# A change to a kernel

A Trainium2 kernel in Tile. Each change is traced through the code before it is run; then its result is given, and at the end why.

## The inputs

The reference program's inputs, by name, type and shape:

~~~text
x: float32 [4096, 256]
adj: int32 [4096, 4096]
L0_gnn_W1: float32 [8, 256, 32]
L0_gnn_a1: float32 [8, 64]
L0_gnn_W2: float32 [8, 256, 32]
L0_gnn_a2: float32 [8, 64]
L1_gnn_w_qkv: float32 [256, 768]
L1_gnn_w_proj: float32 [256, 256]
L1_gnn_b_proj: float32 [256]
L1_gnn_w1: float32 [256, 1024]
L1_gnn_b1: float32 [1024]
L1_gnn_w2: float32 [1024, 256]
L1_gnn_b2: float32 [256]
L1_gnn_g1: float32 [256]
L1_gnn_be1: float32 [256]
L1_gnn_g2: float32 [256]
L1_gnn_be2: float32 [256]
~~~

## The kernel

This version passes the check below. Parts that the changes do not touch are left out, as marked.

~~~python
from contextlib import ExitStack
import concourse.bass as bass
import concourse.tile as tile
from concourse import mybir
from concourse.masks import make_identity
from concourse._compat import with_exitstack
F32 = mybir.dt.float32
BF = mybir.dt.bfloat16
F16 = mybir.dt.float16
F8 = mybir.dt.float8e4
# ... lines 11 to 16 stand in the diff
PSUM = bass.MemoryType.PSUM
DRAM = bass.MemoryType.DRAM
P = 128
BIG = 2.0**100
LRELU = 0.2
LN_EPS = 1e-5
@with_exitstack
def general_layers(
    ctx: ExitStack,
    tc: tile.TileContext,
    x: bass.AP,
    adj: bass.AP,
# ... lines 29 to 44 left out
):
    nc = tc.nc
    N, D = x.shape
    H, _, O = gat_w1.shape
    F = w1.shape[1]
    NT = N // P
    DC = D // P
    FC = F // P
    NB = 512
    NNB = N // NB
    TB = NB // P
    MC = 8
    NMC = NT // MC
    HC = P // O
# ... lines 59 to 61 left out
    const = ctx.enter_context(tc.tile_pool(name="const", bufs=1))
# ... lines 63 to 69 left out
    ident = const.tile([P, P], BF, name="ident")
# ... lines 71 to 73 left out
    KR = 2 * H + 1
# ... lines 75 to 86 left out
    with tc.tile_pool(name="ps_x", bufs=4, space=PSUM) as ps_x:
        for q in range(NT // 4):
# ... lines 89 to 92 left out
            for c in range(DC):
                pt = ps_x.tile([P, NB], F32, name="pt")
# ... lines 95 to 104 left out
    def to_rows(dst, cols, k, ps_pool):
        for q in range(NT // 8):
            pr = ps_pool.tile([KR, 8, P], BF, name="pr", tag="turn")
# ... lines 108 to 128 left out
    def row_peaks(peak, t, v, score, ps_pool, pool):
        part = pool.tile([P, H, NNB], F32, name="part")
        for w in range(NNB):
            cols = slice(w * NB, (w + 1) * NB)
            for hp in range(H // 2):
                ps = ps_pool.tile([P, 2, NB], F32, name="ps_peak")
# ... lines 135 to 140 left out
    def shift_rows(peak, tops, ps_pool, pool):
        cols = pool.tile([P, NT, KR], BF, name="shift_cols")
# ... lines 143 to 170 left out
    def gat_layer(src_t, dst_t, w, a, first):
        with ExitStack() as layer:
            prep = layer.enter_context(tc.tile_pool(name="prep", bufs=1))
            w_ext = prep.tile([P, DC, D + 2 * H], F32, name="w_ext")
# ... lines 175 to 199 left out
            with ExitStack() as scope:
                rows = scope.enter_context(tc.tile_pool(name="rows", bufs=3))
                work = scope.enter_context(tc.tile_pool(name="peak_work", bufs=2))
                once = scope.enter_context(tc.tile_pool(name="peak_once", bufs=1))
                ps_t = scope.enter_context(tc.tile_pool(name="ps_t", bufs=2, space=PSUM))
# ... lines 205 to 229 left out
                stage = None
                for t in range(NT):
                    v = load_rows(rows, t, first)
                    if first:
                        if t % 2 == 0:
                            stage = work.tile([P, NT, 2 * P], BF, name="stage")
                        for q in range(NT // 8):
                            pt = ps_t.tile([P, 8, P], BF, name="pv", tag="turn")
                            for m in range(8):
                                mt = 8 * q + m
# ... lines 240 to 243 left out
                        if t % 2 == 1:
                            at = t // 2 % 2 * 2 * P
# ... lines 246 to 255 left out
            vals = layer.enter_context(tc.tile_pool(name="vals", bufs=1))
            biases = layer.enter_context(tc.tile_pool(name="biases", bufs=5))
            work = layer.enter_context(tc.tile_pool(name="gat_work", bufs=2))
            tail = layer.enter_context(tc.tile_pool(name="gat_tail", bufs=1))
            ps_s = layer.enter_context(tc.tile_pool(name="ps_s", bufs=2, space=PSUM))
            ps_a = layer.enter_context(tc.tile_pool(name="ps_a", bufs=2, space=PSUM))
            ps_m = layer.enter_context(tc.tile_pool(name="ps_m", bufs=2, space=PSUM))
            v_sb = new_values(vals, "v_sb")
            for t in range(NT):
                pv = ps_m.tile([P, NB], F32, name="misc")
# ... lines 266 to 287 left out
            for nb in range(NNB):
                cols = slice(nb * NB, (nb + 1) * NB)
# ... lines 290 to 294 left out
                for c in range(DC):
                    num = tail.tile([P, NB], F32, name="num")
                    den = tail.tile([P, NB], F32, name="den")
                    for hp in range(c * HC // 2, (c + 1) * HC // 2):
                        slope = work.tile([P, 2, NB], F32, name="slope")
                        for j in range(2):
                            h = 2 * hp + j
                            pr = ps_m.tile([P, NB], F32, name="misc")
# ... lines 303 to 314 left out
                        for mt in range(NT):
                            ps = ps_s.tile([P, 2, NB], F32, name="ps")
# ... lines 317 to 383 left out
    wts = ctx.enter_context(tc.tile_pool(name="wts", bufs=1))
    vals = ctx.enter_context(tc.tile_pool(name="t_vals", bufs=1))
    ln = ctx.enter_context(tc.tile_pool(name="ln", bufs=1))
# ... lines 387 to 391 left out
    g1_sb = by_feature(g1, DC, "g1_sb")
    be1_sb = by_feature(be1, DC, "be1_sb")
# ... lines 394 to 399 left out
    wp_sb = wts.tile([P, DC, D], F32, name="wp_sb")
# ... lines 401 to 438 left out
    with tc.tile_pool(name="qkv_w", bufs=1) as qkv_w, tc.tile_pool(
        name="ps_q", bufs=4, space=PSUM
    ) as ps_q:
        wq_sb = qkv_w.tile([P, DC, 3 * D], F32, name="wq_sb")
        nc.sync.dma_start(wq_sb, w_qkv.rearrange("(c p) e -> p c e", p=P))
        for nb in range(NNB):
            cols = slice(nb * NB, (nb + 1) * NB)
# ... lines 446 to 462 left out
            for t in range(TB):
                pv = ps_q.tile([P, NB], F32, name="misc")
# ... lines 465 to 475 left out
    with ExitStack() as scope:
        rows = scope.enter_context(tc.tile_pool(name="t_rows", bufs=3))
        work = scope.enter_context(tc.tile_pool(name="t_peak_work", bufs=2))
        once = scope.enter_context(tc.tile_pool(name="t_peak_once", bufs=1))
        ps_p = scope.enter_context(tc.tile_pool(name="t_ps_p", bufs=3, space=PSUM))
        ps_t = scope.enter_context(tc.tile_pool(name="t_ps_t", bufs=2, space=PSUM))
# ... lines 482 to 498 left out
    work = ctx.enter_context(tc.tile_pool(name="t_work", bufs=2))
    tail = ctx.enter_context(tc.tile_pool(name="t_tail", bufs=1))
    ps_s = ctx.enter_context(tc.tile_pool(name="t_ps_s", bufs=2, space=PSUM))
    ps_a = ctx.enter_context(tc.tile_pool(name="t_ps_a", bufs=2, space=PSUM))
    ps_m = ctx.enter_context(tc.tile_pool(name="t_ps_m", bufs=2, space=PSUM))
    for nb in range(NNB):
        cols = slice(nb * NB, (nb + 1) * NB)
# ... lines 506 to 509 left out
        for c in range(DC):
            den = ln.tile([P, NB], F32, name="t_den", tag="dev")
            for hp in range(c * HC // 2, (c + 1) * HC // 2):
                av = ps_a.tile([P, NB], F32, name="av")
                for mt in range(NT):
                    ps = ps_s.tile([P, 2, NB], F32, name="ps")
# ... lines 516 to 560 left out
        HB = NB // 2
        for u in range(2):
# ... lines 563 to 576 left out
            for t in range(HB // P):
                at = u * HB + t * P
# ... lines 579 to 604 left out
class Checks:
    def __init__(self, nc, pool, n):
        self.nc = nc
        self.ok = pool.tile([P, n], F32, name="checks")
        nc.vector.memset(self.ok, 1.0)
        self.n = 0
    def column(self, rows=P):
        self.n += 1
        return self.ok[:rows, self.n - 1 : self.n]
    def below(self, pool, values, bound):
        top = pool.tile([P, 1], F32, name="check_top", tag="check_top")
        self.nc.vector.tensor_reduce(
            top, values, AX.X, ALU.max, apply_absolute_value=True
        )
        self.nc.vector.tensor_scalar(self.column(), top, bound, None, op0=ALU.is_le)
    def above(self, pool, values, bound):
        low = pool.tile([values.shape[0], 1], F32, name="check_low", tag="check_low")
        self.nc.vector.tensor_reduce(low, values, AX.X, ALU.min)
        self.nc.vector.tensor_scalar(
            self.column(values.shape[0]), low, bound, None, op0=ALU.is_ge
# ... lines 625 to 631 stand in the diff
    def __init__(self, nc, blocks, tiles):
        self.nc, self.blocks, self.tiles = nc, blocks, tiles
    def load(self, to, at, cols=slice(None)):
        end = at + to.shape[1]
        for block, start, n in zip(self.blocks, block_starts(self.tiles), self.tiles):
            a, b = max(at, start), min(end, start + n)
            if a < b:
                self.nc.sync.dma_start(
                    to[:, a - at : b - at, :],
                    block[(a - start) * P : (b - start) * P, cols].rearrange(
# ... lines 642 to 645 left out
def graph_attention(
    ctx: ExitStack,
    tc: tile.TileContext,
    adj: bass.AP,
    rows,
    mask_d,
    weights,
    checks: Checks,
):
    nc = tc.nc
    N = adj.shape[0]
    H, D, O = weights[0][0].shape
    DC = D // P
    NT = N // P
    NL = len(weights)
    STARTS = [block_starts(tiles) for tiles in TILES]
    BT = max(max(tiles) for tiles in TILES)
# ... lines 663 to 670 stand in the diff
    BW = 6 * VW
    dram = ctx.enter_context(tc.tile_pool(name="g_dram", bufs=1, space=DRAM))
# ... lines 673 to 681 stand in the diff
    ps = ctx.enter_context(tc.tile_pool(name="g_ps", bufs=1, space=PSUM))
    ident = keep.tile([P, P], BF, name="g_ident")
# ... lines 684 to 692 stand in the diff
    once = keep.tile([P, P], F8, name="g_once")
    nc.scalar.activation(once, ident, AF.Identity, saturate=False)
# ... lines 695 to 748 stand in the diff
                w[:, c * P : (c + 1) * P, :].rearrange("h p o -> p h o"),
            )
        a_sb = rows_p.tile([P, H, 2, O], F32, name="g_rows")
        nc.sync.dma_start(
            a_sb.rearrange("p h s o -> p (h s o)"), spread(a, [[0, P], [1, H * 2 * O]])
        )
        wa = rows_p.tile([P, H, O], F32, name="g_rows")
        for c in range(DC):
            for s in range(2):
                nc.vector.tensor_tensor(
                    wa,
                    L.w_ext[:, c, 0:D].rearrange("p (h o) -> p h o", o=O),
                    a_sb[:, :, s, :],
                    op=ALU.mult,
                )
                nc.vector.tensor_reduce(
                    L.w_ext[:, c, D + s * H : D + (s + 1) * H], wa, AX.X, ALU.add
                )
        L.negd = keep.tile([P, NT, H], F32, name=f"g_negd{l}")
        L.r = keep.tile([P, NT, H], F32, name=f"g_r{l}")
        L.tops = keep.tile([P, NT], F32, name=f"g_tops{l}")
        L.ft = {}
        layers.append(L)
    def features(l, q):
        L = layers[l]
        x_nat = rows_p.tile([P, G, D], F32, name="g_rows")
# ... lines 775 to 781 stand in the diff
                )
# ... lines 783 to 789 stand in the diff
                L.w_ext[:, c, D : D + H],
                L.ft[q][:, c, :],
                start=(c == 0),
                stop=(c == DC - 1),
            )
        sr = rows_p.tile([H, HB], F32, name="g_rows")
        nc.scalar.copy(sr, pr[:H, :])
# ... lines 797 to 803 stand in the diff
                L.ft[q][:, c, t * P : (t + 1) * P],
                L.w_ext[:, c, :],
                start=(c == 0),
                stop=(c == DC - 1),
            )
        at = G * q + t
        nc.vector.tensor_scalar(
            L.negd[:, at, :], pv[:, D + H : D + 2 * H], -1.0, None, op0=ALU.mult
        )
        nc.scalar.activation(L.r[:, at, :], pv[:, D : D + H], AF.Exp, scale=LRELU - 1.0)
        nc.vector.tensor_reduce(
            L.tops[:, at : at + 1], pv[:, :D], AX.X, ALU.max, apply_absolute_value=True
        )
        prod = some.tile([P, H, 2, V1], F32, name="g_prod")
        big = some.tile([P, 2, H], F32, name="g_big")
        for i in range(2):
            nc.scalar.activation(big[:, i, :], L.negd[:, at, :], AF.Exp, scale=(-1.0, -LRELU)[i])
            nc.vector.tensor_scalar(prod[:, :, i, O], big[:, i, :], UP, None, op0=ALU.mult)
        nc.vector.tensor_tensor(
            prod[:, :, :, :O],
            pv[:, :D].rearrange("p (h o) -> p h o", o=O).unsqueeze(2).to_broadcast([P, H, 2, O]),
            prod[:, :, :, O : O + 1].to_broadcast([P, H, 2, O]),
            op=ALU.mult,
        )
# ... lines 828 to 834 stand in the diff
            (L.tops, VALUE_MAX),
            (L.negd.rearrange("p t h -> p (t h)"), DST_MAX),
# ... lines 837 to 850 stand in the diff
            later.pop(0)()
    def s_fetch(l, nb, p):
        s_b = s_p.tile([P, 2, W], F32, name="s_b")
        first, n = STARTS[l][nb] * P, TILES[l][nb] * P
        for j in range(2):
# ... lines 856 to 881 stand in the diff
        first = STARTS[l][nb]
        at = slice(first, first + n)
        cols = slice(2 * p * O, (2 * p + 2) * O)
        held = {}
# ... lines 886 to 888 left out
        def block(name, last):
            return ep.tile([P, BT, 2, last], F32, name=name)[:, :n]
        def step_load():
            held["x"] = block("e_x", O)
            rows[l].load(held["x"].rearrange("p t j o -> p t (j o)"), first, cols)
        def step_sum():
            y = block("e_y", V1)
            halves = ev[0][:, : 2 * n]
            nc.vector.tensor_tensor(
                halves[:, :, :VW], halves[:, :, :VW], halves[:, :, VW:], op=ALU.add
# ... lines 899 to 901 left out
            for j in range(2):
                over = broad[:, :, 0, j * V1 : (j + 1) * V1]
                nc.vector.tensor_tensor(y[:, :, j, :], over, sums[j][1], op=ALU.subtract)
            nc.vector.tensor_tensor(
                y, y, L.r[:, at, 2 * p : 2 * p + 2].unsqueeze(3).to_broadcast(wide), op=ALU.mult
            )
            for j in range(2):
                nc.vector.tensor_tensor(y[:, :, j, :], y[:, :, j, :], sums[j][0], op=ALU.add)
            held["y"] = y
        def step_divide():
            y = held["y"]
# ... lines 913 to 927 stand in the diff
            nc.sync.dma_start(
                rows[l + 1].blocks[nb][:, cols].rearrange("(t p) d -> p t d", p=P),
                held["ex"].rearrange("p t j o -> p t (j o)"),
            )
        later.extend([step_load, step_sum, step_divide, step_out])
    groups = [
        (l, nb, p, g)
        for l in range(NL)
        for nb in range(len(TILES[l]))
        for p in range(H // 2)
        for g in range(NG)
    ]
# ... lines 940 to 1019 stand in the diff
            banks = -(-2 * tiles // 3)
            acc = [ps.tile([P, 512], F32, name=f"bank{k}") for k in range(banks)]
            place = []
            for n in range(tiles):
# ... lines 1024 to 1026 left out
                spots.append((k, BW if k < banks - 1 else 2 * VW * (2 * tiles - 3 * k) + (n - k) * VW))
                place.append(spots)
            until = [max(n for n in range(tiles) for k, _ in place[n] if k == b) for b in range(banks)]
            opened = set()
        if g == NG - 1:
            ev = (
                ep.tile([P, 2 * BT, 2 * VW], F32, name="ev_broad"),
# ... lines 1034 to 1040 stand in the diff
                over = heads.rearrange("p j (k v) -> p k j v", k=2)[:, :, :, V1:]
                (k_m, o_m), (k_0, o_0), (k_1, o_1) = place[n]
                todo = [
                    (k_0, acc[k_0][:, o_0 : o_0 + 2 * VW], s_of_m[0], heads[:, 0, :]),
                    (k_1, acc[k_1][:, o_1 : o_1 + VW], s_of_m[1], heads[:, 1, :VW]),
                    (k_1, acc[k_1][:, o_1 : o_1 + VW], s_of_m[1], heads[:, 1, VW:]),
                    (
                        k_m,
                        acc[k_m][:, o_m : o_m + 2 * VW].rearrange(
                            "p (k j v) -> p k j v", k=2, j=2
                        ),
                        masks[l, nb][g][:, w, m, at],
# ... lines 1053 to 1061 stand in the diff
                for k in range(banks):
                    if until[k] == n:
                        a, b = 3 * k, min(3 * k + 3, 2 * tiles)
                        nc.scalar.copy(
                            ev[0][:, a:b].rearrange("p s v -> p (s v)"),
                            acc[k][:, : (b - a) * 2 * VW],
                        )
                        a, b = k, k + 1 if k < banks - 1 else tiles
                        start_at = BW if k < banks - 1 else 2 * VW * (2 * tiles - 3 * k)
                        nc.scalar.copy(
# ... lines 1072 to 1084 stand in the diff
@with_exitstack
def unshifted_transformer(
    ctx: ExitStack,
    tc: tile.TileContext,
    rows,
    mask_d,
    w_qkv: bass.AP,
    w_proj: bass.AP,
# ... lines 1093 to 1103 left out
):
    nc = tc.nc
    N, D = out.shape
    DC = D // P
    F = w1.shape[1]
    FC = F // P
    NT = N // P
    NB = 512
    NNB = N // NB
    TB = NB // P
    MC = 8
    HC = 4
    O = P // HC
    SCALE = O**-0.5
    QI = HC * NB // P
# ... lines 1119 to 1124 left out
    wts = ctx.enter_context(tc.tile_pool(name="u_wts", bufs=1))
# ... lines 1126 to 1130 left out
    g1_sb = by_feature(g1, DC, "u_g1")
    be1_sb = by_feature(be1, DC, "u_be1")
# ... lines 1133 to 1166 left out
    def turned(res, gamma, beta, ln, ps_pool):
        hn = ln.tile([P, DC, NB], F32, name="ln_cols")
        for c in range(DC):
            pt = ps_pool.tile([P, NB], F32, name="misc")
            for t in range(TB):
                nc.tensor.transpose(
                    pt[:, t * P : (t + 1) * P], res[:, t, c * P : (c + 1) * P], ident_f
                )
            nc.scalar.activation(
                hn[:, c, :],
                pt,
                AF.Identity,
                bias=beta[:, c : c + 1],
                scale=gamma[:, c : c + 1],
            )
# ... lines 1182 to 1189 stand in the diff
                nc.sync.dma_start(
# ... lines 1191 to 1200 stand in the diff
            def ready(nb):
                xs = some.tile([P, TB, D], F32, name="u_x")
# ... lines 1203 to 1218 stand in the diff
                            nc.tensor.matmul(
                                pq,
                                wq_sb[:, k, i * D + c * P : i * D + (c + 1) * P],
                                hn[:, k, :],
# ... lines 1223 to 1225 left out
                        nc.scalar.copy(halves[:, 0, c, :], pq)
                        nc.vector.tensor_tensor(
                            halves[:, 1, c, :], pq, halves[:, 0, c, :], op=ALU.subtract
                        )
                    for kind in range(2):
                        nc.sync.dma_start(
# ... lines 1232 to 1239 stand in the diff
                        nc.tensor.matmul(
                            pv[:, :D],
                            hn[:, k, t * P : (t + 1) * P],
                            wq_sb[:, k, 2 * D : 3 * D],
                            start=(k == 0),
# ... lines 1245 to 1270 stand in the diff
            ps = ps_s.tile([P, 2, NB], F32, name="u_ps")
            for j in range(2):
                h = c * HC + 2 * u + j
                nc.tensor.matmul(
                    ps[:, j, :],
                    k_st[:, h, mt * P : (mt + 1) * P],
                    q_st[:, h, :],
# ... lines 1278 to 1280 left out
            nc.scalar.activation(ps, ps, AF.Exp, scale=SCALE)
            e = work.tile([P, 2, NB], F32, name="u_e")
            nc.vector.scalar_tensor_tensor(e, mask, 0.0, ps, op0=ALU.not_equal, op1=ALU.mult)
            return e
        def four(to, lefts, es, start, stop):
# ... lines 1286 to 1309 left out
        def quad_end(nb, c):
            at = nb * DC + c
            cols = slice(nb * NB, (nb + 1) * NB)
# ... lines 1313 to 1318 left out
            def step_invert():
                inv = tail.tile([P, QI], F32, name="u_inv")
                nc.vector.reciprocal(inv, dens[:, at, :])
                nc.sync.dma_start(spread(inv_d[at], [[QI, P], [1, QI]]), inv)
            def step_spread():
                wide = tail.tile([P, NB], F32, name="u_wide")
                for j in range(HC):
                    nc.sync.dma_start(
                        wide[j * O : (j + 1) * O, :],
                        spread(inv_d[at, j : j + 1, :], [[0, O], [1, NB]]),
                    )
                sums_of["wide"] = wide
            def step_out():
                num = sums_of.pop((nb, c))
                nc.vector.tensor_tensor(num, num, sums_of["wide"], op=ALU.mult)
                nc.sync.dma_start(att_d[c, :, cols], num)
            later.extend([step_load, step_invert, step_spread, step_out])
# ... lines 1336 to 1344 stand in the diff
            if i < len(units):
                nb, c, mt = units[i]
                if c == DC - 1 and mt % MC == 2 and nb + 1 < NNB:
                    if mt < MC:
                        load_queries(nb + 1)
                    load_chunk(nb + 1, mt // MC)
                es_of[i] = [weights(*units[i], 0)]
            if 0 <= i - 2 < len(units):
                weigh(*units[i - 2], es_of[i - 2])
            if i < len(units):
                es_of[i].append(weights(*units[i], 1))
                if i % 2 == 1:
                    both_of[i] = []
                    for u in range(HC // 2):
                        both = work.tile([P, 2, NB], F32, name="u_both", bufs=6)
                        nc.gpsimd.tensor_tensor(both, es_of[i - 1][u], es_of[i][u], op=ALU.add)
                        both_of[i].append(both)
            if i >= 5 and i % 2 == 1:
                total(*units[i - 4], both_of.pop(i - 4))
            if i % 2 == 0 and later:
                later.pop(0)()
        while later:
# ... lines 1367 to 1383 stand in the diff
        nc.sync.dma_start(w2_sb, w2.rearrange("(c p) e -> p c e", p=P))
        inside = big.tile(list(dens.shape), F32, name="u_inside")
        nc.vector.tensor_scalar(inside, dens, DEN_MIN, DEN_MAX, op0=ALU.max, op1=ALU.min)
        nc.vector.tensor_tensor(inside, inside, dens, op=ALU.is_equal)
        nc.vector.tensor_reduce(checks.column(), inside, AX.XY, ALU.min)
# ... lines 1389 to 1412 left out
        for nb in range(NNB):
# ... lines 1414 to 1432 left out
            for t in range(TB):
                at = t * P
# ... lines 1435 to 1460 left out
):
    nc = tc.nc
    N, D = x.shape
    flags = ctx.enter_context(tc.tile_pool(name="flags", bufs=1))
    count = flags.tile([1, 1], I32, name="unsafe")
    with ExitStack() as scope:
        dram = scope.enter_context(tc.tile_pool(name="layers_d", bufs=1, space=DRAM))
        rows = [Rows(nc, [x], [N // P])]
        for l, tiles in enumerate(TILES):
            blocks = [
# ... lines 1471 to 1473 left out
        mask_d = [
            dram.tile([N // 512, P, 4 * 512], U8, name=f"mask{i}") for i in range(N // 512)
        ]
        some = scope.enter_context(tc.tile_pool(name="checks_p", bufs=1))
        checks = Checks(nc, some, 64)
        graph_attention(tc, adj, rows, mask_d, [(gat_w1, gat_a1), (gat_w2, gat_a2)], checks)
        unshifted_transformer(tc, rows[2], mask_d, *rest, checks)
        held = some.tile([P, 1], F32, name="held")
# ... lines 1482 to 1484 left out
        with tc.tile_pool(name="ps_held", bufs=1, space=PSUM) as ps_h:
# ... lines 1486 to 1497 left out
def kernel(**inputs):
# ... lines 1499 to 1505 left out
    for name in _INS:
        a = _np.ascontiguousarray(inputs[name])
        arrays[f"in_{name}_dram"] = a
        args.append(
            nc.dram_tensor(
# ... lines 1511 to 1513 left out
    for i, (shape, dtype) in enumerate(_OUTS):
        dt = _mybir.dt.from_np(_np.dtype(dtype))
        args.append(nc.dram_tensor(f"out_{i}_dram", shape, dt, kind="ExternalOutput").ap())
# ... lines 1517 to 1521 left out
~~~

## The check

Each version is built for the chip and then run in the instruction-level simulator with its race detector on. The run must end, and the outputs must be finite and agree with the reference within bounds. A version can fail by a data race, a semaphore race, a deadlock, NaN or inf, wrong values, a read of memory that it has not written, or a refusal by the build. The simulator fills memory that was never written with NaN and refuses most reads of bytes that still belong to an earlier tile. Tile gives a tile its slot at its first write; tiles of one tag take their slots in the order in which the code first writes them, while other ready work may be reordered; a deadlock over slots is found when the kernel is built.

## Change 1, to the kernel above

~~~diff
--- before.py
+++ after.py
@@ -11,6 +11,7 @@
 I32 = mybir.dt.int32
 I8 = mybir.dt.int8
 U8 = mybir.dt.uint8
+U16 = mybir.dt.uint16
 AF = mybir.ActivationFunctionType
 ALU = mybir.AluOpType
 AX = mybir.AxisListType
@@ -625,7 +626,7 @@
         )
 def spread(src, ap):
     return bass.AP(tensor=src.tensor, offset=src.offset, ap=ap)
-TILES = ((4, 4, 8, 8, 8), (8, 8, 8, 8))
+TILES = ((8, 8, 8, 8), (8, 8, 8, 8))
 def block_starts(tiles):
     return [sum(tiles[:i]) for i in range(len(tiles))]
 class Rows:
@@ -663,8 +664,8 @@
     W = BT * P
     HB = 512
     NW = W // HB
-    MC = 8
     G = 4
+    PER = HB // P
     NG = NT // G
     V1 = O + 1
     VW = 2 * V1
@@ -673,9 +674,9 @@
     s_d = [dram.tile([H, N], F32, name=f"s_d{l}") for l in range(NL)]
     keep = ctx.enter_context(tc.tile_pool(name="g_keep", bufs=1))
     some = ctx.enter_context(tc.tile_pool(name="g_some", bufs=2))
-    mask_p = ctx.enter_context(tc.tile_pool(name="g_mask", bufs=11))
+    mask_p = ctx.enter_context(tc.tile_pool(name="g_mask", bufs=10))
     stage_p = ctx.enter_context(tc.tile_pool(name="g_stage", bufs=2))
-    rows_p = ctx.enter_context(tc.tile_pool(name="g_rows", bufs=3))
+    rows_p = ctx.enter_context(tc.tile_pool(name="g_rows", bufs=2))
     t_p = ctx.enter_context(tc.tile_pool(name="g_t", bufs=3))
     s_p = ctx.enter_context(tc.tile_pool(name="g_s", bufs=2))
     ep = ctx.enter_context(tc.tile_pool(name="g_ep", bufs=1))
@@ -684,9 +685,15 @@
     make_identity(nc, ident)
     ident_f = keep.tile([P, P], F32, name="g_ident_f")
     make_identity(nc, ident_f)
+    ident_h = keep.tile([P, P], F16, name="g_ident_h")
+    nc.vector.tensor_copy(ident_h, ident)
     vst = [keep.tile([P, G, H, 2 * VW], F16, name=f"vst{q}") for q in range(NG)]
     def turn_bank(shape, dtype):
         return ps.tile(shape, dtype, name="turn", tag="turn", bufs=2)
+    spare = []
+    def spare_bank():
+        spare.append(0)
+        return ps.tile([P, 512], F32, name=f"bank{(len(spare) - 1) % 6}")
     tiny = keep.tile([P, 2], F16, name="g_tiny")
     nc.vector.memset(tiny, 2.0**-10)
     nc.vector.tensor_scalar(tiny, tiny, 2.0**-10, None, op0=ALU.mult)
@@ -695,54 +702,73 @@
     pt = turn_bank([P, HB], F32)
     nc.tensor.matmul(pt[:, 0:2], once, tiny, start=True, stop=True)
     nc.vector.tensor_scalar(checks.column(), pt[:, 0:1], 2.0**-20, None, op0=ALU.is_equal)
+    bits = keep.tile([P, P], F16, name="g_bits")
+    seen = keep.tile([P, 3], F32, name="g_seen")
+    for at, pattern in ((0, 0x38), (32, 0x8000), (64, 0x3880), (96, 0x80)):
+        nc.vector.memset(bits[at : at + 32].bitcast(U16), pattern)
+    pt = turn_bank([P, P], F16)
+    nc.tensor.transpose(pt, bits, ident_h)
+    for k, pattern in enumerate((0x38, 0x8000, 0x3880)):
+        nc.vector.tensor_scalar(
+            seen[:, k : k + 1], pt[:, 32 * k : 32 * k + 1].bitcast(U16), float(pattern), None,
+            op0=ALU.is_equal,
+        )
+    nc.vector.tensor_reduce(checks.column(), seen, AX.X, ALU.min)
     masks = {}
-    def mask_loads(w, k, t):
-        r = rows_p.tile([P, MC * P], I32, name="g_rows")
-        at = w * HB + t * P
-        nc.sync.dma_start(r, adj[at : at + P, k * MC * P : (k + 1) * MC * P])
-        return r
-    staged = {}
-    def mask_turn(w, k, t, r):
-        if t == 0:
-            if w == 0:
-                staged[0] = mask_p.tile([P, 2, G, HB], F8, name="mask")
-                views = [staged[0][:, i : i + 1] for i in range(2)]
-                masks.setdefault((0, 0), []).extend(views)
-            else:
-                staged[0] = stage_p.tile([P, 2, G, HB], F8, name="stage")
-        v = rows_p.tile([P, MC, P], BF, name="adj_bf", bufs=2)
+    loaded, clipped, built = {}, {}, {}
+    def mask_load(nb, c, i):
+        r = rows_p.tile([P, 2, G * P], I32, name="g_adj", bufs=3)
+        at = STARTS[0][nb] * P + i * 2 * P
+        nc.sync.dma_start(
+            r,
+            adj[at : at + 2 * P, c * G * P : (c + 1) * G * P].rearrange("(k r) m -> k r m", r=2),
+        )
+        loaded[nb, c, i] = r
+    def mask_clip(nb, c, i):
+        v = rows_p.tile([P, G * P, 2], F8, name="adj_8", bufs=4)
         nc.vector.tensor_scalar(
-            v.rearrange("p m s -> p (m s)"), r, 1.0, -(2.0**-30), op0=ALU.min, op1=ALU.max
-        )
-        pt = turn_bank([P, MC, P], BF)
-        for m in range(MC):
-            nc.tensor.transpose(pt[:, m, :], v[:, m, :], ident)
-        nc.scalar.activation(
-            staged[0].rearrange("p i g n -> p (i g) n")[:, :, t * P : (t + 1) * P],
-            pt,
-            AF.Identity,
+            v.rearrange("p m r -> p r m"),
+            loaded.pop((nb, c, i)),
+            1.0,
+            -(2.0**-30),
+            op0=ALU.min,
+            op1=ALU.max,
             saturate=False,
         )
-        if t == HB // P - 1:
+        clipped[nb, c, i] = v.rearrange("p m r -> p (m r)").bitcast(F16)
+        load_ahead(1)
+    def mask_turn(nb, c, i):
+        if i == 0:
+            pool, name = (mask_p, "mask") if nb == 0 else (stage_p, "stage")
+            built[nb, c] = pool.tile([P, NW, G, HB], F8, name=name)
+            if nb == 0:
+                masks.setdefault((0, 0), []).append(built[nb, c])
+        v = clipped.pop((nb, c, i))
+        pt = turn_bank([P, G, P], F16)
+        for m in range(G):
+            nc.tensor.transpose(pt[:, m, :], v[:, m * P : (m + 1) * P], ident_h)
+        to = built[nb, c][:, i // 2].bitcast(U16)
+        nc.scalar.activation(to[:, :, i % 2 * P : (i % 2 + 1) * P], pt.bitcast(U16), AF.Copy)
+        if i % 2 == 1:
+            w = STARTS[0][nb] // PER + i // 2
             nc.sync.dma_start(
-                mask_d[w][2 * k : 2 * k + 2].rearrange("c p n -> p c n"),
-                staged[0].rearrange("p i g n -> p i (g n)").bitcast(U8),
+                mask_d[w][c], built[nb, c][:, i // 2].rearrange("p g n -> p (g n)").bitcast(U8)
             )
     def mask_fetch(l, nb, c):
         b = mask_p.tile([P, NW, G, HB], F8, name="mask")
-        first = STARTS[l][nb] * P // HB
-        n = TILES[l][nb] * P // HB
-        for i in range(n):
+        first = STARTS[l][nb] // PER
+        for i in range(NW):
             nc.sync.dma_start(
                 b[:, i].rearrange("p g n -> p (g n)").bitcast(U8), mask_d[first + i][c]
             )
-        masks.setdefault((l, nb), []).append(b[:, :n])
+        masks.setdefault((l, nb), []).append(b)
     class Layer:
         pass
     layers = []
-    for l, (w, a) in enumerate(weights):
+    def weights_of(l):
+        w, a = weights[l]
         L = Layer()
-        L.w_ext = keep.tile([P, DC, D + 2 * H], F32, name=f"g_w_ext{l}")
+        L.w_ext = keep.tile([P, DC, D + 2 * H], F32, name="g_w_ext")
         for c in range(DC):
             nc.sync.dma_start(
                 L.w_ext[:, c, 0:D].rearrange("p (h o) -> p h o", o=O),
@@ -775,7 +801,7 @@
         rows[l].load(x_nat, G * q)
         L.ft[q] = stage_p.tile([P, DC, HB], F32, name="g_ft", tag="stage")
         for c in range(DC):
-            pt = turn_bank([P, HB], F32)
+            pt = spare_bank()
             for t in range(G):
                 nc.tensor.transpose(
                     pt[:, t * P : (t + 1) * P], x_nat[:, t, c * P : (c + 1) * P], ident_f
@@ -783,7 +809,7 @@
             nc.scalar.copy(L.ft[q][:, c, :], pt)
     def term_rows(l, q):
         L = layers[l]
-        pr = turn_bank([P, HB], F32)
+        pr = spare_bank()
         for c in range(DC):
             nc.tensor.matmul(
                 pr[:H, :],
@@ -797,7 +823,7 @@
         nc.sync.dma_start(s_d[l][:, q * HB : (q + 1) * HB], sr)
     def values(l, q, t):
         L = layers[l]
-        pv = turn_bank([P, 512], F32)
+        pv = spare_bank()
         for c in range(DC):
             nc.tensor.matmul(
                 pv[:, : D + 2 * H],
@@ -828,7 +854,7 @@
         part = prod.rearrange("p h i v -> p h (i v)")
         halves = vst[q][:, t].rearrange("p h (k v) -> p h k v", k=2)
         nc.scalar.copy(halves[:, :, 0, :], part)
-        nc.vector.tensor_tensor(halves[:, :, 1, :], part, halves[:, :, 0, :], op=ALU.subtract)
+        nc.gpsimd.tensor_tensor(halves[:, :, 1, :], part, halves[:, :, 0, :], op=ALU.subtract)
     def check_values(l):
         L = layers[l]
         for values_, bound in (
@@ -837,14 +863,6 @@
             (L.r.rearrange("p t h -> p (t h)"), R_MAX),
         ):
             checks.below(some, values_, bound)
-    def preparation(l, q):
-        steps = [lambda: (term_rows(l, q), values(l, q, 0))]
-        steps += [lambda t=t: values(l, q, t) for t in range(1, G)]
-        if q + 1 < NG:
-            steps.insert(0, lambda: features(l, q + 1))
-        else:
-            steps.append(lambda: check_values(l))
-        return steps
     later = []
     def take(n=1):
         for _ in range(min(n, len(later))):
@@ -856,26 +874,27 @@
             row = s_d[l][2 * p + j : 2 * p + j + 1, first : first + n]
             nc.sync.dma_start(s_b[:, j, :n], spread(row, [[0, P], [1, n]]))
         return s_b
-    def compare(l, nb, p, g, s_b):
-        L = layers[l]
-        nw = TILES[l][nb] * P // HB
-        t8 = t_p.tile([P, 2, NW, G, HB], F8, name="t8")
-        for i in range(G):
-            mt = g * G + i
+    def compare(i):
+        l, nb, p, g = groups[i]
+        L, s_b = layers[l], s_of[l, nb, p]
+        t8 = s8[i] = t_p.tile([P, 2, NW, G, HB], F8, name="t8")
+        def step(k):
+            mt = g * G + k
             for j in range(2):
-                to = t8[:, j, :nw, i, :]
-                s = s_b[:, j, : nw * HB].rearrange("p (w n) -> p w n", n=HB)
+                to = t8[:, j, :, k, :]
+                s = s_b[:, j, :].rearrange("p (w n) -> p w n", n=HB)
                 negd = L.negd[:, mt, 2 * p + j : 2 * p + j + 1]
-                if j == 1 or mt % MC == MC - 1:
+                if j == 1 or mt % 8 == 7:
                     nc.scalar.activation(to.bitcast(I8), s, AF.Sign, bias=negd, scale=-1.0)
                 else:
                     nc.vector.tensor_scalar(to, s, negd, None, op0=ALU.is_ge, saturate=False)
-        both = t8[:, :, :nw].rearrange("p j w g n -> p j (w g n)").bitcast(I32)
-        mask = masks[l, nb][g].rearrange("p w g n -> p (w g n)").bitcast(I32)
-        nc.vector.tensor_tensor(
-            both, both, mask.unsqueeze(1).to_broadcast(list(both.shape)), op=ALU.bitwise_and
-        )
-        return t8
+        def mask():
+            both = t8.rearrange("p j w g n -> p j (w g n)").bitcast(I32)
+            m32 = masks[l, nb][g].rearrange("p w g n -> p (w g n)").bitcast(I32)
+            nc.vector.tensor_tensor(
+                both, both, m32.unsqueeze(1).to_broadcast(list(both.shape)), op=ALU.bitwise_and
+            )
+        return [lambda k=k: step(k) for k in range(G)] + [mask]
     def pair_end(l, nb, p, ev):
         L = layers[l]
         n = TILES[l][nb]
@@ -913,15 +932,15 @@
             checks.above(ep, y[:, :, :, O].rearrange("p t j -> p (t j)"), GAT_DEN_MIN)
             inv = ep.tile([P, BT, 2], F32, name="e_inv")[:, :n]
             nc.vector.reciprocal(inv, y[:, :, :, O])
-            z = block("e_z", O)
+            z = y[:, :, :, :O]
             nc.vector.tensor_tensor(
-                z, y[:, :, :, :O], inv.unsqueeze(3).to_broadcast([P, n, 2, O]), op=ALU.mult
+                z, z, inv.unsqueeze(3).to_broadcast([P, n, 2, O]), op=ALU.mult
             )
             ex = block("e_ex", O)
             nc.scalar.activation(ex, z, AF.Exp)
             held["z"], held["ex"] = z, ex
         def step_out():
-            z, ex, x = (held[k].rearrange("p t j o -> p (t j o)") for k in ("z", "ex", "x"))
+            z, ex, x = (held[k].rearrange("p t j o -> p (t j) o") for k in ("z", "ex", "x"))
             nc.vector.tensor_scalar(ex, ex, 1.0, -1.0, op0=ALU.min, op1=ALU.add)
             nc.vector.scalar_tensor_tensor(ex, z, 0.0, ex, op0=ALU.max, op1=ALU.add)
             nc.vector.tensor_tensor(ex, ex, x, op=ALU.add)
@@ -940,80 +959,80 @@
     per_block = H // 2 * NG
     turns = {}
     for nb in range(1, len(TILES[0])):
-        first, n = STARTS[0][nb] * P // HB, TILES[0][nb] * P // HB
-        units = [
-            (first + i, k, t) for k in range(NT // MC) for i in range(n) for t in range(HB // P)
-        ]
-        since, until = (NG, 3 * NG) if nb == 1 else (0, 3 * NG + 3)
+        units = [(nb, c, k) for c in range(NG) for k in range(2 * NW)]
+        since = (nb - 1) * per_block + (NG if nb == 1 else 0)
+        until = nb * per_block - 4
         for u, unit in enumerate(units):
-            at = (nb - 1) * per_block + since + u * (until - since) // len(units)
-            turns.setdefault(at, []).append(unit)
-    ordered = [u for i in sorted(turns) for u in turns[i]]
-    loaded = {}
-    AHEAD = 2
-    def load_turns(n):
-        while ordered and n > 0:
-            u = ordered.pop(0)
-            loaded[u] = mask_loads(*u)
-            n -= 1
+            turns.setdefault(since + u * (until - since) // len(units), []).append(unit)
+    own = [(0, c, k) for c in range(NG) for k in range(2 * NW)]
+    for c in range(5, NG):
+        turns[c - 5] = own[2 * NW * c : 2 * NW * (c + 1)]
+    coming = own[: 5 * 2 * NW] + [u for i in sorted(turns) for u in turns[i]]
     s_of = {}
     s8 = {}
     def following(l, nb):
         if nb + 1 < len(TILES[l]):
             return l, nb + 1
         return (l + 1, 0) if l + 1 < NL else None
-    def beside(i):
+    def load_ahead(n):
+        for _ in range(min(n, len(coming))):
+            mask_load(*coming.pop(0))
+    def fetches(i):
         l, nb, p, g = groups[i]
         if g == 2:
             nxt = (l, nb, p + 1) if p + 1 < H // 2 else (l, nb + 1, 0)
             if nxt[1] < len(TILES[l]):
                 s_of[nxt] = s_fetch(*nxt)
-        for u in turns.get(i, ()):
-            mask_turn(*u, loaded.pop(u))
-            load_turns(1)
         if p + 1 == H // 2 and following(l, nb):
-            for c in ((0, 1, 2), (), (), (3,), (4,), (5,), (6,), (7,))[g]:
+            for c in ((0, 1), (), (2,), (3,), (4,), (5,), (6,), (7,))[g]:
                 mask_fetch(*following(l, nb), c)
-    def prepare(i):
-        if i < len(groups):
-            l, nb, p, g = groups[i]
-            s8[i] = compare(l, nb, p, g, s_of[l, nb, p])
-    slots = []
-    per = HB // P
-    first_units = [(0, k, t) for k in range(NT // MC) for t in range(per)]
+    def begin(l, first):
+        if l == 0:
+            weights_of(0)
+        features(l, 0)
+        queue = own[: 2 * NW * 5] if l == 0 else []
+        if l == 0:
+            load_ahead(3)
+        for q in range(NG):
+            if q + 1 < NG:
+                features(l, q + 1)
+            units = queue[2 * NW * (q - 3) : 2 * NW * (q - 2)] if q >= 3 else []
+            term_rows(l, q)
+            for t in range(G):
+                values(l, q, t)
+                if units:
+                    mask_clip(*units[t])
+                    if t > 0:
+                        mask_turn(*units[t - 1])
+            if units:
+                mask_turn(*units[-1])
+            take()
+            if q == 1:
+                s_of[l, 0, 0] = s_fetch(l, 0, 0)
+            if q in (5, 6):
+                for step in compare(first + q - 5):
+                    step()
+        check_values(l)
     ev = acc = None
+    ordered = {mybir.EngineType.PE, mybir.EngineType.Activation, mybir.EngineType.DVE}
+    ctx.enter_context(tc.manual_schedule(engines=ordered))
     for i, (l, nb, p, g) in enumerate(groups):
-        start = nb == 0 and p == 0
-        if start and g == 0:
-            features(l, 0)
-            for q in range(2):
-                for step in preparation(l, q):
-                    step()
-            while l > 0 and later:
-                take()
-            if l == 0:
-                own = [mask_loads(*u) for u in first_units[:AHEAD]]
-                for j in range(per):
-                    mask_turn(*first_units[j], own.pop(0))
-                    own.append(mask_loads(*first_units[j + AHEAD]))
-            s_of[l, 0, 0] = s_fetch(l, 0, 0)
-            for step in preparation(l, 2):
-                step()
-            prepare(i)
-            prepare(i + 1)
-        if start and g + 3 < NG:
-            slots = preparation(l, g + 3)
-        beside(i)
-        if start and l == 0 and g % 2 == 0 and g + 2 < NG:
-            for j in range(per):
-                u = (g // 2 + 1) * per + j
-                mask_turn(*first_units[u], own.pop(0))
-                if u + AHEAD < len(first_units):
-                    own.append(mask_loads(*first_units[u + AHEAD]))
-                else:
-                    load_turns(1)
-        if not (i + 2 < len(groups) and groups[i + 2][1:] in ((0, 0, 0), (0, 0, 1))):
-            prepare(i + 2)
+        if nb == 0 and p == 0 and g == 0:
+            begin(l, i)
+        if l + 1 < NL and nb == 1 and p == 0 and g == 0:
+            weights_of(l + 1)
+        fetches(i)
+        ahead = []
+        if i + 2 < len(groups) and groups[i + 2][1:] not in ((0, 0, 0), (0, 0, 1)):
+            ahead = compare(i + 2)
+        side = [lambda u=u: mask_turn(*u) for u in turns.get(i, ()) if u in clipped]
+        late = [u for u in turns.get(i, ()) if u not in clipped]
+        for u in late:
+            side += [lambda u=u: mask_clip(*u), lambda u=u: mask_turn(*u)]
+        side.append(take)
+        if i >= NG - 6:
+            for u in turns.get(i + 1, ()):
+                side.append(lambda u=u: mask_clip(*u))
         t8 = s8.pop(i)
         tiles = TILES[l][nb]
         if g == 0:
@@ -1034,7 +1053,7 @@
                 ep.tile([P, BT, VW], F32, name="ev_narrow"),
             )
         for n in range(tiles):
-            w, at = n // per, slice(n % per * P, (n % per + 1) * P)
+            w, at = n // PER, slice(n % PER * P, (n % PER + 1) * P)
             for m in range(G):
                 s_of_m = [t8[:, j, w, m, at] for j in range(2)]
                 heads = vst[g][:, m, 2 * p : 2 * p + 2]
@@ -1053,9 +1072,9 @@
                         over,
                     ),
                 ]
-                for i_, (k, to, left, right) in enumerate(todo):
+                for at_, (k, to, left, right) in enumerate(todo):
                     last = g == NG - 1 and m == G - 1 and until[k] == n
-                    last = last and all(k != other[0] for other in todo[i_ + 1 :])
+                    last = last and all(k != other[0] for other in todo[at_ + 1 :])
                     nc.tensor.matmul(to, left, right, start=k not in opened, stop=last)
                     opened.add(k)
             if g == NG - 1:
@@ -1072,13 +1091,14 @@
                             ev[1][:, a:b].rearrange("p s v -> p (s v)"),
                             acc[k][:, start_at : start_at + (b - a) * VW],
                         )
-            if slots:
-                slots.pop(0)()
-        while slots:
-            slots.pop(0)()
+            due = len(side) * (n + 1) // tiles - len(side) * n // tiles
+            for _ in range(due):
+                side.pop(0)()
+            if n % 2 == 0 or n == tiles - 1:
+                if ahead:
+                    ahead.pop(0)()
         if g == NG - 1:
             pair_end(l, nb, p, ev)
-        take()
     take(len(later))
 DEN_MIN = 1e-20
 DEN_MAX = 1e20
@@ -1182,8 +1202,11 @@
         return hn
     with ExitStack() as scope:
         vals = scope.enter_context(tc.tile_pool(name="u_vals", bufs=1))
+        k_st = vals.tile([P, DC * HC, N], F16, name="u_k")
         v_sb = vals.tile([P, NT, D], F32, name="u_v")
-        k_st = vals.tile([P, DC * HC, N], F16, name="u_k")
+        blocks = scope.enter_context(tc.tile_pool(name="u_blocks", bufs=2))
+        masks = scope.enter_context(tc.tile_pool(name="u_masks", bufs=5))
+        block_tiles = {}
         def stack(to, i, order, cols):
             for a, kind in enumerate(order):
                 first = half_d[i, kind, 0, 0:1, cols]
@@ -1191,10 +1214,23 @@
                     to[a * O : (a + 1) * O],
                     spread(first, [[N, O], [O * N, DC * HC], [1, NB]]),
                 )
+        def load_queries(nb):
+            q_st = blocks.tile([P, DC * HC, NB], F16, name="u_q")
+            stack(q_st, 0, (0, 1, 0, 1), slice(nb * NB, (nb + 1) * NB))
+            block_tiles[nb] = q_st, []
+        def load_chunk(nb, k):
+            b = masks.tile([P, MC, NB], U8, name="u_mask")
+            nc.sync.dma_start(
+                b.rearrange("p (c m) n -> p c (m n)", c=2),
+                mask_d[nb][2 * k : 2 * k + 2].rearrange("c p n -> p c n"),
+            )
+            block_tiles[nb][1].append(b)
         with ExitStack() as qkv:
             qkv_w = qkv.enter_context(tc.tile_pool(name="u_qkv_w", bufs=1))
             some = qkv.enter_context(tc.tile_pool(name="u_qkv", bufs=2))
-            ln = qkv.enter_context(tc.tile_pool(name="u_ln", bufs=3))
+            ln = qkv.enter_context(tc.tile_pool(name="u_ln", bufs=2))
+            lnc = qkv.enter_context(tc.tile_pool(name="u_lnc", bufs=2))
+            hv = qkv.enter_context(tc.tile_pool(name="u_hv", bufs=3))
             ps_q = qkv.enter_context(tc.tile_pool(name="u_ps_q", bufs=8, space=PSUM))
             wq_sb = qkv_w.tile([P, DC, 3 * D], F32, name="u_wq")
             nc.sync.dma_start(wq_sb, w_qkv.rearrange("(c p) e -> p c e", p=P))
@@ -1203,16 +1239,16 @@
                 rows.load(xs, nb * TB)
                 return normed(xs, ln)
             standing = {nb: ready(nb) for nb in range(2)}
-            across = turned(standing.pop(0), g1_sb, be1_sb, ln, ps_q)
+            across = turned(standing.pop(0), g1_sb, be1_sb, lnc, ps_q)
             for nb in range(NNB):
                 cols = slice(nb * NB, (nb + 1) * NB)
                 hn = across
                 if nb + 2 < NNB:
                     standing[nb + 2] = ready(nb + 2)
                 if nb + 1 < NNB:
-                    across = turned(standing.pop(nb + 1), g1_sb, be1_sb, ln, ps_q)
+                    across = turned(standing.pop(nb + 1), g1_sb, be1_sb, lnc, ps_q)
                 for i in (1, 0):
-                    halves = some.tile([P, 2, DC, NB], F16, name="u_halves")
+                    halves = hv.tile([P, 2, DC, NB], F16, name="u_halves")
                     for c in range(DC):
                         pq = ps_q.tile([P, NB], F32, name="misc")
                         for k in range(DC):
@@ -1232,8 +1268,6 @@
                             half_d[i, kind, :, :, cols].rearrange("c p n -> p c n"),
                             halves[:, kind],
                         )
-                    if i == 1:
-                        stack(k_st[:, :, cols], 1, (0, 0, 1, 1), cols)
                 for t in range(TB):
                     pv = ps_q.tile([P, NB], F32, name="misc")
                     for k in range(DC):
@@ -1245,26 +1279,20 @@
                             stop=(k == DC - 1),
                         )
                     nc.scalar.copy(v_sb[:, nb * TB + t, :], pv[:, :D])
-        blocks = scope.enter_context(tc.tile_pool(name="u_blocks", bufs=2))
-        masks = scope.enter_context(tc.tile_pool(name="u_masks", bufs=5))
+                for b in (nb - 1,) if nb + 1 < NNB else (nb - 1, nb):
+                    if b >= 0:
+                        at = slice(b * NB, (b + 1) * NB)
+                        stack(k_st[:, :, at], 1, (0, 0, 1, 1), at)
+                    if b == 0:
+                        load_queries(0)
+                if 2 <= nb < 2 + NT // MC:
+                    load_chunk(0, nb - 2)
         work = scope.enter_context(tc.tile_pool(name="u_work", bufs=10))
         tail = scope.enter_context(tc.tile_pool(name="u_tail", bufs=1))
         ps_s = scope.enter_context(tc.tile_pool(name="u_ps_s", bufs=3, space=PSUM))
         ps_a = scope.enter_context(tc.tile_pool(name="u_ps_a", bufs=1, space=PSUM))
-        block_tiles = {}
         sums_of = {}
         later = []
-        def load_queries(nb):
-            q_st = blocks.tile([P, DC * HC, NB], F16, name="u_q")
-            stack(q_st, 0, (0, 1, 0, 1), slice(nb * NB, (nb + 1) * NB))
-            block_tiles[nb] = q_st, []
-        def load_chunk(nb, k):
-            b = masks.tile([P, MC, NB], U8, name="u_mask")
-            nc.sync.dma_start(
-                b.rearrange("p (c m) n -> p c (m n)", c=2),
-                mask_d[nb][2 * k : 2 * k + 2].rearrange("c p n -> p c n"),
-            )
-            block_tiles[nb][1].append(b)
         def weights(nb, c, mt, u):
             q_st, chunks = block_tiles[nb]
             mask = chunks[mt // MC][:, mt % MC, :].unsqueeze(1).to_broadcast([P, 2, NB])
@@ -1336,9 +1364,6 @@
         units = [(nb, c, mt) for nb in range(NNB) for c in range(DC) for mt in range(NT)]
         es_of = {}
         both_of = {}
-        load_queries(0)
-        for k in range(NT // MC):
-            load_chunk(0, k)
         ordered = {mybir.EngineType.PE, mybir.EngineType.Activation, mybir.EngineType.DVE}
         scope.enter_context(tc.manual_schedule(engines=ordered))
         for i in range(len(units) + 5):
@@ -1367,17 +1392,17 @@
             later.pop(0)()
     with ExitStack() as scope:
         big = scope.enter_context(tc.tile_pool(name="u_big", bufs=1))
+        ln = scope.enter_context(tc.tile_pool(name="u_ln2", bufs=2))
         tail = scope.enter_context(tc.tile_pool(name="u_ff", bufs=2))
-        ln = scope.enter_context(tc.tile_pool(name="u_ln2", bufs=2))
         ps_m = scope.enter_context(tc.tile_pool(name="u_ps_m", bufs=8, space=PSUM))
+        wp_sb = big.tile([P, DC, D], F32, name="u_wp")
+        nc.sync.dma_start(wp_sb, w_proj.rearrange("(c p) e -> p c e", p=P))
         def by_row(src, name):
             t = big.tile([P, D], F32, name=name)
             nc.sync.dma_start(t, spread(src, [[0, P], [1, D]]))
             return t.unsqueeze(1).to_broadcast([P, TB, D])
         bp_sb = by_row(b_proj, "u_bp")
         b2_sb = by_row(b2, "u_b2")
-        wp_sb = big.tile([P, DC, D], F32, name="u_wp")
-        nc.sync.dma_start(wp_sb, w_proj.rearrange("(c p) e -> p c e", p=P))
         w1_sb = big.tile([P, DC, F], F32, name="u_w1")
         nc.sync.dma_start(w1_sb, w1.rearrange("(c p) f -> p c f", p=P))
         w2_sb = big.tile([P, FC, D], F32, name="u_w2")
~~~

### Trace

1. Hunks in order.
 - `U16` is added; `TILES` row 0 becomes four blocks of 8.
 - `PER` replaces `per`; `g_mask` goes 11→10 and `g_rows` 3→2. `ident_h`, `bits` and `seen` join `g_keep`. `spare_bank` uses tags bank0..bank5.
 - A 16-bit transpose probe is added. Masks go through `g_adj` (3), `adj_8` (4), "turn", then "mask" or "stage".
 - `g_w_ext` becomes one tag for both layers, filled by `weights_of`. Preparation moves to spare banks, and one subtract moves to gpsimd.
 - `compare` returns five steps; `e_z` goes; new `turns`, `begin` and manual order of PE, ACT and DVE.
 - Transformer: `u_blocks` and `u_masks` open earlier, `ln` is split, k stacks and chunk loads move. The last scope only reorders allocations.

2. Sizes: the eight `mask_fetch` chunks give NG = 8, NT = 32, N = 4096. D=256, H=8, O=32, DC=2 fit the shapes (HC = 4, c = 0..1). So NW=2, PER=4, V1=33, VW=66, `per_block`=32. PSUM is 2 "turn" banks plus ceil(16/3)=6 banks, 8 in all.

3. Is the packed mask laid out as before? `r[k, r, m]` holds adj row at+2k+r. `v[k, m, r]` puts the two fp8 bytes side by side, so the F16 view is [128, 512]. Transposing 128 columns gives pt[m, k], and its U16 copy to columns `i % 2 * P` writes bytes 2k and 2k+1 of a 256-byte half. Byte n is therefore row n of that half, and four units fill both w. The order is right.

4. Can the bits suffer? A byte is 0x38, 0x00 or 0x80, so no 16-bit word is a NaN. The Trainium skill's PSUM page says 2-byte transposes write pairs as aligned words; unit step and 128 elements satisfy that. ACT copies U16 through fp32, exact below 2^24. The probe fills partitions 0, 32, 64 and 96 onward, and after the transpose columns 0, 32, 64 hold 0x38, 0x8000, 0x3880 on every partition, which is what the three `is_equal` compare. `seen` has all three columns written before the reduce.

5. Load and clip order. `coming` is own[:20] followed by the sorted turns. `load_ahead(3)` starts it and each clip adds one load, so every `loaded.pop` has its entry provided clips follow that order. In `begin(0)` q=3..7 clip c=0..4. At i=0,1,2 c=5,6,7 arrive as `late`; from i=2 the next group's units are clipped early. i=7 clips turns[8], and i=8 finds them in `clipped` because the `due` sums empty `side`. `g_adj` holds three loads: the fourth waits for a clip already issued. `adj_8` never needs more than its four slots: at most two units are clipped ahead for the next group, and the turns come before the next clips.

6. Are masks built before they are read? `compare(0)` at q=5 needs c=0, built at q=3; `compare(1)` at q=6 needs c=1, from q=4. `compare(5)` at i=3 needs c=5 from i=0; 6 and 7 follow likewise. For nb=1, units land at 8+u*20//32, the last at 27. Fetches are c=0,1 at 24 (built by 12), c=3 at 27 (17), c=7 at 31 (27). For nb=2 the last turn is 59, against c=7 fetched at 63. Every DRAM read follows its write in code, and Tile makes the dependency.

7. Mask slots: eight live and two fetched at g=0 make ten. The fetch of c=2 reuses chunk 0, whose last readers are the matmuls of p=3, g=0. c=7 needs chunk 5, last read by the matmuls of g=5. No slot waits on a later instruction.

8. Does the ordered schedule deadlock over t8? At i, t8[i], t8[i+1], t8[i+2] fill three slots, and the third waits only for matmuls of i-1. `ahead` has five items; pops at n=0,2,4,6,7 drain it. `s_b` for the next pair is fetched at g=2, while the older pair's last compare was issued at its g=5. Closed.

9. Spare banks against accumulators: `begin(1)` follows the ACT copies which evict the last pair, and `acc` follows all of `begin`'s reads of spare banks. Each bank tag advances in code order.

10. The old full drain of `later` before layer 1 is gone. Do layer 1 features read unwritten rows? At i=128 four steps remain. `take()` after q=0..3 issues load, sum, divide and out. `features(1,6)`, the first reader of block 3, is called at q=5, after `step_out`. Earlier pairs finish within four of their following eight groups.

11. The `s_fetch(l,0,0)` at q=1 spans 1024 columns; `term_rows` of q=0 and 1 wrote them. `weights_of(1)` at i=32 reuses `g_w_ext` after every layer 0 reader was issued. `a_sb` and `wa` use exactly the two `g_rows` slots. The stage tag alternates ft[q] and ft[q+1]; mask stages begin at i=8 and end before 128.

12. `z` in place: `inv` reads y's column O before z writes columns 0..31; column O stays. The `(t j) o` view of z keeps stride 33 uniformly. The gpsimd subtract touches SBUF only.

13. Space, bytes: vst 67584, masks 40960, stage 8192, t8 24576, s_b 16384, rows_p 24576, g_some about 4400, g_ep about 16850, keep about 8000, checks about 300: near 211,800 of about 212,800. Some lines of `pair_end` are left out, so the total cannot be closed. The change itself is +8192−4096−2048−2176+about 544, roughly 416. A refusal remains possible.

14. Transformer: at nb=1 block 0 is stacked and `load_queries(0)` runs, after both halves of block 0 were written; the last trip stacks 6 and 7. Chunks 0..3 load at nb=2..5, after `block_tiles[0]` exists. `ln` with 2: `ready(nb+2)` coexists with one standing block. `lnc` holds nb and nb+1. The body of `normed` is left out. qkv with early blocks is about 166 KiB plus `ln`, constants: no sign of excess.

15. No fault follows from the printed lines. The riskiest new access is layer 1's read of block 3, closed by `take()` at q=3 preceding `features(l, q + 1)` at q=5; the remaining risk is SBUF space. A pass is forecast.

Verdict before the run: it passes the check (chance of passing: 82 in 100).

### Result

The version read memory that it had not written, or went out of bounds.

~~~text
RuntimeError: Attempt to read data for sbuf tensor mask_1118 (id: 174) accessed memory that's partially uninitialized
~~~

## Trying a fix

The message says that an SBUF tile named mask, mask_1118, id 174, was read before all its bytes were written. The fetched tiles get both `b[:, i]`, and the four units of a built tile name 4 x 256 bytes per `g`, so by the printed order each chunk is complete before `compare`. What is new is the write: `to` recasts the F8 slice to U16 and is sliced only afterwards, while the DMA and the matmuls use F8 offsets. Likely those units disagree, in the address or in the dependence on the second half, so a read finds bytes unwritten. The U16 copy in `mask_turn` set it off. A repair has to name written bytes in the tile's own dtype. `clipped` has the same recast-then-slice form and is mended alike.

~~~diff
--- before.py
+++ after.py
@@ -736,5 +736,5 @@
             saturate=False,
         )
-        clipped[nb, c, i] = v.rearrange("p m r -> p (m r)").bitcast(F16)
+        clipped[nb, c, i] = v.rearrange("p m r -> p (m r)")
         load_ahead(1)
     def mask_turn(nb, c, i):
@@ -747,7 +747,14 @@
         pt = turn_bank([P, G, P], F16)
         for m in range(G):
-            nc.tensor.transpose(pt[:, m, :], v[:, m * P : (m + 1) * P], ident_h)
-        to = built[nb, c][:, i // 2].bitcast(U16)
-        nc.scalar.activation(to[:, :, i % 2 * P : (i % 2 + 1) * P], pt.bitcast(U16), AF.Copy)
+            nc.tensor.transpose(
+                pt[:, m, :], v[:, 2 * m * P : 2 * (m + 1) * P].bitcast(F16), ident_h
+            )
+        half = i % 2 * 2 * P
+        nc.scalar.activation(
+            built[nb, c][:, i // 2, :, half : half + 2 * P],
+            pt.bitcast(F8),
+            AF.Identity,
+            saturate=False,
+        )
         if i % 2 == 1:
             w = STARTS[0][nb] // PER + i // 2
~~~

Each unit now writes 256 F8 elements of every `g`, the same bytes as before, in the units that the DMA and the matmuls use; 1.0 and 0.0 survive the F8 copy. No tile or slot is added. The risks are that the narrowing view `pt.bitcast(F8)` is refused, and that the recast was not the source of the unwritten bytes, since the message names no reader. A tight SBUF total is unchanged. The odds are near even. Chance of passing: 42 in 100.

The patched version read memory that it had not written, or went out of bounds.

~~~text
RuntimeError: Attempt to read data for sbuf tensor mask_1118 (id: 174) accessed memory that's partially uninitialized
~~~

### A second try, on top of the first

The same tile and id show that the first try's cause was wrong: the recast was no fault, so its lines go back. The tile is built only in part because a step is dropped. In the loop over `n`, `due` is computed from `len(side)`, but `side.pop(0)` shrinks that list, so the differences do not sum to its first length. At i=0 `side` holds nine steps; the eight trips take 1, 1, 1, 1, 1, 1, 0 and 1, seven in all. Left are the last `mask_turn` of c=5 and `take`, and `side` is rebuilt at i=1. Half of `w` = 1 of that chunk stays unwritten when it is read. The change dropped `while slots:`, which drained the old list. A repair has to run every step once: fix the length before the loop. `ahead` needs nothing: five steps, five pops.

~~~diff
--- before.py
+++ after.py
@@ -736,5 +736,5 @@
             saturate=False,
         )
-        clipped[nb, c, i] = v.rearrange("p m r -> p (m r)")
+        clipped[nb, c, i] = v.rearrange("p m r -> p (m r)").bitcast(F16)
         load_ahead(1)
     def mask_turn(nb, c, i):
@@ -747,14 +747,7 @@
         pt = turn_bank([P, G, P], F16)
         for m in range(G):
-            nc.tensor.transpose(
-                pt[:, m, :], v[:, 2 * m * P : 2 * (m + 1) * P].bitcast(F16), ident_h
-            )
-        half = i % 2 * 2 * P
-        nc.scalar.activation(
-            built[nb, c][:, i // 2, :, half : half + 2 * P],
-            pt.bitcast(F8),
-            AF.Identity,
-            saturate=False,
-        )
+            nc.tensor.transpose(pt[:, m, :], v[:, m * P : (m + 1) * P], ident_h)
+        to = built[nb, c][:, i // 2].bitcast(U16)
+        nc.scalar.activation(to[:, :, i % 2 * P : (i % 2 + 1) * P], pt.bitcast(U16), AF.Copy)
         if i % 2 == 1:
             w = STARTS[0][nb] // PER + i // 2
@@ -1060,4 +1053,5 @@
                 ep.tile([P, BT, VW], F32, name="ev_narrow"),
             )
+        n_side = len(side)
         for n in range(tiles):
             w, at = n // PER, slice(n % PER * P, (n % PER + 1) * P)
@@ -1099,5 +1093,5 @@
                             acc[k][:, start_at : start_at + (b - a) * VW],
                         )
-            due = len(side) * (n + 1) // tiles - len(side) * n // tiles
+            due = n_side * (n + 1) // tiles - n_side * n // tiles
             for _ in range(due):
                 side.pop(0)()
~~~

With a fixed `n_side` the shares telescope to the whole list by the last trip: nine of nine at i=0, and no clip, turn or `take` is lost in any group. All four units of each chunk are then written before `compare` and the fetches. No tile is added, and the build has already accepted the space. The remaining risk is a fault hidden behind this one, in layer 1 or in the moved transformer loads, since more steps now run than before. Chance of passing: 88 in 100.

The patched version passed the check.

The run confirms the fixed length: the patched version passed, though it was not run on a chip. It is a cure and gives up nothing of the change. The recast lines stand as the change wrote them. The first try's "each chunk is complete before `compare`" is false of chunks 5, 6 and 7, and its "The U16 copy in `mask_turn` set it off" and "A repair has to name written bytes in the tile's own dtype" are false too. No other place needs mending.

## Why change 1 failed

The rule comes from the code: differences of floor quotients over eight trips are sure to add up to the whole list only when all are taken of one fixed length; for some short lists, as of one or three steps, the shrinking length happens to give the whole too. The earlier kernel took one item per trip and then drained the list.

A chip would be harmed: leftover bytes would act as mask bits, and the `mask_d` store inside the dropped turn is missing too (not run).

The trace in hindsight. Step 5 is wrong where it says "because the `due` sums empty `side`". The sum telescopes only for a fixed length, and that was assumed although the pop stands in the same loop. Running the nine steps of group 0 by hand would have left two over. For group 7, which step 5 cites, the three steps do all run; the claim fails for groups 0, 1 and 2.

Step 6 inherits the error in "needs c=5 from i=0; 6 and 7 follow likewise". Its "Every DRAM read follows its write in code" is false too: the dropped turns hold the only stores to `mask_d[1][5]`, `mask_d[1][6]` and `mask_d[1][7]`, which layer 1 and the transformer read. A list of five also leaves one clip behind, which `u not in clipped` picks up in the next group, so lists can lengthen. Step 10 counts on a `take` in every group for layer 0 pairs, which rests on the same emptying. Its "Earlier pairs finish within four of their following eight groups" is false for the pair that ends at group 15: at group 19 the list has six steps, four are popped, and the `take` behind them is lost. At group 128 onward `side` is only `take`, which does run. Step 15 is wrong in "No fault follows from the printed lines": the loop that loses the steps is printed whole.

To carry over. When work is spread over loop trips by a difference of floor quotients, check that the length in it stays fixed while items are popped, or that a drain loop takes what is left in time, and run the longest list by hand, above all where a final drain loop was removed.
